# A change to a kernel

A Trainium2 kernel in Tile. Each change is traced through the code before it is run; then its result is given, and at the end why.

## The inputs

From the reference program:

~~~python
kernel_name = 'mk_decoder_preln_d2_seqx_r4_3b2358'
~~~

The reference program's inputs, by name, type and shape:

~~~text
x: float32 [16, 112, 512]
ctx_2048: float32 [16, 375, 512]
mask_BxSx4224_bf0: bool [16, 112, 1056]
L0_attn_weight_qkv: float32 [768, 512]
L0_attn_weight_proj: float32 [512, 512]
L0_xattn_ln_w: float32 [512]
L0_xattn_ln_b: float32 [512]
L0_xattn_wq: float32 [2048, 512]
L0_xattn_wq_scale: float32 []
L0_xattn_q_in_scale: float32 [512]
L0_xattn_wqx: float32 [2048, 512]
L0_xattn_wqx_scale: float32 []
L0_xattn_qx_in_scale: float32 [512]
L0_xattn_wk: float32 [1024, 512]
L0_xattn_wk_scale: float32 []
L0_xattn_k_in_scale: float32 [512]
L0_xattn_wv: float32 [1024, 512]
L0_xattn_wv_scale: float32 []
L0_xattn_v_in_scale: float32 [512]
L0_xattn_w_kv_x: float32 [2048, 512]
L0_xattn_qln_w: float32 [128]
L0_xattn_qln_b: float32 [128]
L0_xattn_kln_w: float32 [128]
L0_xattn_kln_b: float32 [128]
L0_xattn_qxln_w: float32 [128]
L0_xattn_qxln_b: float32 [128]
L0_xattn_kxln_w: float32 [128]
L0_xattn_kxln_b: float32 [128]
L0_xattn_wproj: float32 [512, 4096]
L0_xattn_proj_w_scale: float32 []
L0_xattn_proj_in_scale: float32 []
L0_xattn_proj_smooth: float32 [4096]
L0_ffn_gate_w: float32 [512, 8]
L0_ffn_w1: float32 [8, 512, 448]
L0_ffn_w2: float32 [8, 448, 512]
L0_ffn_w3: float32 [8, 512, 448]
L0_ffn_sw1: float32 [512, 448]
L0_ffn_sw2: float32 [448, 512]
L0_ffn_sw3: float32 [512, 448]
L0_ffn_expert_bias: float32 [8]
L1_attn_Wq: float32 [512, 512]
L1_attn_bq: float32 [512]
L1_attn_Wk: float32 [512, 512]
L1_attn_bk: float32 [512]
L1_attn_Wv: float32 [512, 512]
L1_attn_bv: float32 [512]
L1_attn_Wo: float32 [512, 512]
L1_attn_bo: float32 [512]
L1_xattn_wq: float32 [512, 512]
L1_xattn_wk: float32 [512, 512]
L1_xattn_wv: float32 [512, 512]
L1_xattn_wo: float32 [512, 512]
L1_ffn_W_up: float32 [2048, 512]
L1_ffn_W_gate: float32 [2048, 512]
L1_ffn_W_down: float32 [512, 2048]
~~~

## The kernel

This version passes the check below. Parts that the changes do not touch are left out, as marked.

~~~python
import math
from contextlib import ExitStack
import concourse.bass as bass
import concourse.tile as tile
from concourse import mybir
from concourse._compat import with_exitstack
from concourse.masks import make_identity
F32 = mybir.dt.float32
BF16 = mybir.dt.bfloat16
U16 = mybir.dt.uint16
AF = mybir.ActivationFunctionType
ALU = mybir.AluOpType
AX = mybir.AxisListType
PSUM = bass.MemoryType.PSUM
DRAM = bass.MemoryType.DRAM
P = 128
B, S, D = 16, 112, 512
SC = 375
CC = 125
NCH = 3
KC = D // P
GB = 4
NB = B // GB
NT = GB * S
E, HID = 8, 448
HC = 112
FQ = 4
SLOTS, SLOT = 4, 6144
NEG = -1.0e30
EPS = 1e-5
ROUND = 1.5 * 2.0**23
FP8_MAX = 448.0
V_LNW, V_LNB, V_INS, V_QLN, V_KLN, V_QXLN, V_KXLN, V_SMOOTH, V_BQ, V_BK, V_END = (
    0, 4, 8, 24, 26, 28, 30, 32, 64, 68, 72,
)
S_WQ, S_WK, S_WV, S_WQX, S_PIN, S_PW, S_END = 0, 1, 2, 3, 4, 5, 6
def bc(ap, shape):
    return ap.to_broadcast(shape)
class Ctx:
    pass
def chunks(slot, at, c, n, rows=P):
    return slot[:rows, at : at + c * n].rearrange("p (c n) -> p c n", c=c)
def row_stats(k, rows, t):
    nc, n = k.nc, len(rows)
    st = k.small.tile([t, n, 6], F32, tag="bn_st", name="bn_st")
    mv = k.small.tile([t, n, 2], F32, tag="bn_mv", name="bn_mv")
    rs = k.small.tile([t, n], F32, tag="bn_rs", name="bn_rs")
    for i, r in enumerate(rows):
        nc.vector.bn_stats(st[:, i, :], r)
        nc.vector.bn_aggr(mv[:, i, :], st[:, i, :])
    nc.scalar.activation(rs, mv[:, :, 1], AF.Sqrt, bias=k.eps[:t])
    nc.vector.reciprocal(rs, rs)
    return mv, rs
def normalize(k, dst, src, mv, rs, i):
    k.nc.vector.tensor_scalar(
        dst, src, mv[:, i, 0:1], rs[:, i : i + 1], ALU.subtract, ALU.mult
    )
def transposed(k, src, t):
    ps = k.psum.tile([P, KC, t], F32, tag="tr", name="ps_xt", bufs=2)
    for c in range(KC):
        k.nc.tensor.transpose(ps[:, c, :], src[:, c * P : (c + 1) * P], k.ident[:t, :t])
    return ps
def block_xt(k, wk, rows, t):
    nc = k.nc
    xt = wk.tile([P, KC, len(rows) * t], F32, tag="xt", name="xt", bufs=2)
    mv, rs = row_stats(k, rows, t)
    for i, r in enumerate(rows):
        xn = wk.tile([t, D], F32, tag="xn", name="xn", bufs=2)
        normalize(k, xn, r, mv, rs, i)
        nc.scalar.copy(xt[:, :, i * t : (i + 1) * t], transposed(k, xn, t))
    return xt
def softmax_rows(k, wk, ps, t, n, kk, scale, mask):
    nc = k.nc
    sc = wk.tile([t, n, kk], F32, tag="sm_s", name="sm_s", bufs=3)
    mx = k.small.tile([t, n], F32, tag="sm_m", name="sm_m")
    sm = k.small.tile([t, n], F32, tag="sm_d", name="sm_d")
# ... lines 77 to 80 left out
        src, scale = sc, 1.0
    else:
        src = ps
    nc.vector.tensor_reduce(mx, src, AX.X, ALU.max)
    nc.vector.tensor_tensor(sc, src, bc(mx.unsqueeze(2), [t, n, kk]), ALU.subtract)
    nc.scalar.activation(sc, sc, AF.Exp, scale=scale)
# ... lines 87 to 90 left out
def narrow_heads(k, wk, xt, t, ng, qw, q_evac, kw, k_evac, v_of, scale, mask):
    nc, n = k.nc, ng * t
    at = wk.tile([P, KC, GB * t], F32, tag="at", name="at", bufs=2)
    for g in range(KC):
        qp = k.psum.tile([P, 512], F32, tag="mm", name="ps_q", bufs=3)
# ... lines 96 to 99 left out
        qt = wk.tile([P, GB * t], F32, tag="qt", name="qt", bufs=2)
        q_evac(qt[:, :n], qp[:, :n], g)
        kp = k.psum.tile([P, 512], F32, tag="mm", name="ps_k", bufs=3)
# ... lines 103 to 113 left out
        for i in range(ng):
            tok = slice(i * t, (i + 1) * t)
            ps = k.psum.tile([t, 4, t], F32, tag="sc", name="ps_s", bufs=2)
            nc.tensor.matmul(ps, qt[:, tok], kd[:, :, tok], start=True, stop=True)
            pr = softmax_rows(k, wk, ps, t, 4, t, scale, mask)
            pt = k.psum.tile([t, 4, t], F32, tag="tr", name="ps_pt", bufs=2)
            for j in range(4):
                nc.tensor.transpose(pt[:, j, :], pr[:, j, :], k.ident[:t, :t])
            ptt = wk.tile([t, 4, t], F32, tag="ptt", name="ptt", bufs=2)
            nc.scalar.copy(ptt, pt)
            av = k.psum.tile([P, t], F32, tag="acc", name="ps_av", bufs=1)
# ... lines 125 to 131 left out
def out_rows(k, at, w, i, t, nk=KC):
    po = k.psum.tile([t, D], F32, tag="mm", name="ps_o", bufs=3)
    for c in range(nk):
        k.nc.tensor.matmul(
            po, at[:, c, i * t : (i + 1) * t], w[:, c, :], start=c == 0, stop=c == nk - 1
        )
    return po
def diagonals(k, pool, n):
    k.diag, k.n_diag = [], 0
    for i in range(2):
        kd = pool.tile([P, 4, n], F32, tag=f"kd{i}", name=f"kd{i}")
        k.nc.gpsimd.memset(kd, 0.0)
        k.diag.append(kd)
def stage_attn0(k):
    nc, slot = k.nc, k.slots["attn0", 0]
# ... lines 147 to 150 left out
    with k.tc.tile_pool(name="s1", bufs=1) as wk:
        mask = wk.tile([P, P], F32, tag="mask", name="mask")
# ... lines 153 to 162 left out
        diagonals(k, wk, GB * P)
        def keep(dst, src, *_):
            nc.scalar.copy(dst, src)
        def keep_k(dst, src, g, j):
            (nc.vector.tensor_copy if j % 2 else nc.scalar.copy)(dst, src)
        total = B * S // P
        rows = [k.x_rows[:, i, :] for i in range(total)]
        for i, row in enumerate(rows):
            nc.scalar.dma_start(out=row, in_=k.a["x_sb"][i * P : (i + 1) * P, :])
        for t0 in range(0, total, GB):
            ng = min(GB, total - t0)
            xt = block_xt(k, wk, rows[t0 : t0 + ng], P)
            vn = wk.tile([P, GB, P], F32, tag="vn", name="vn", bufs=2)
            for i in range(ng):
                pv = k.psum.tile([P, P], F32, tag="mm", name="ps_v", bufs=3)
# ... lines 178 to 198 left out
def load_residual(k):
    rows = k.x_dram.rearrange("(s b) d -> b s d", b=B)
    for b in range(B):
        k.nc.sync.dma_start(out=k.x[:, b, :], in_=rows[b])
def to_fp8(k, y, m, t):
    nc = k.nc
    nc.vector.tensor_scalar(y, y, FP8_MAX, -FP8_MAX, ALU.min, ALU.max)
    nc.vector.tensor_scalar(m.bitcast(U16), y.bitcast(U16), 0x7F80, None, ALU.bitwise_and)
    nc.vector.tensor_scalar(m, m, 2.0**-6, 1.5 * 2.0**20, ALU.max, ALU.mult)
    nc.vector.tensor_tensor(t, y, m, ALU.add)
    nc.vector.tensor_tensor(t, t, m, ALU.subtract)
def head_norm(k, wk, x, t, n):
    nc = k.nc
    mean = k.small.tile([t, n], F32, tag=f"hn_m{n}", name="hn_m")
    var = k.small.tile([t, n], F32, tag=f"hn_v{n}", name="hn_v")
    sq = wk.tile([t, n, P], F32, tag="sq", name="sq", bufs=1)
# ... lines 215 to 221 left out
    nc.gpsimd.tensor_tensor(x, x, bc(var.unsqueeze(2), [t, n, P]), ALU.mult)
def scaled_shift(k, dst, src, at):
    k.nc.scalar.activation(
        dst, src, AF.Identity, bias=k.vec[:, at + 1 : at + 2], scale=k.vec[:, at : at + 1]
    )
def project_heads(k, wk, av, acc, wp, h0, first, last):
    nc = k.nc
    y = wk.tile([P, 4, S], BF16, tag="cat_y", name="cat_y", bufs=2)
    m = wk.tile([P, 4, S], BF16, tag="cat_m", name="cat_m", bufs=2)
    t = wk.tile([P, 4, S], F32, tag="cat_t", name="cat_t", bufs=2)
    nc.vector.tensor_tensor(
        y, av, bc(k.r_smooth[:, h0 : h0 + 4].unsqueeze(2), [P, 4, S]), ALU.mult
    )
    to_fp8(k, y, m, t)
    for h in range(4):
        nc.tensor.matmul(
            acc, t[:, h, :], wp[:, h, :], start=first and h == 0, stop=last and h == 3
        )
def add_scaled(k, b, acc):
    k.nc.vector.scalar_tensor_tensor(
        k.x[:, b, :], acc, k.c_proj[:S], k.x[:, b, :], ALU.mult, ALU.add
    )
def stage_fp8_self(k):
    nc = k.nc
    slots = [k.slots["self", q] for q in range(4)]
    with k.tc.tile_pool(name="s2a", bufs=1) as wk:
        for b in range(B):
            z = k.x[:, b, :]
            for i in range(2):
                mv, rs = row_stats(k, [z], S)
                xn = wk.tile([S, D], F32, tag=f"xn{i}", name=f"xn{i}", bufs=2)
# ... lines 253 to 255 left out
            ln = wk.tile([P, KC, S], F32, tag="ln", name="ln", bufs=2)
# ... lines 257 to 260 left out
            y = wk.tile(sh, BF16, tag="xq_y", name="xq_y")
            m = wk.tile(sh, BF16, tag="xq_m", name="xq_m")
            xq = wk.tile(sh, F32, tag="xq", name="xq", bufs=2)
# ... lines 264 to 268 left out
            acc = k.psum.tile([S, D], F32, tag="acc", name="ps_acc", bufs=1)
            for q in range(4):
# ... lines 271 to 274 left out
                qk = wk.tile([S, 6, P], F32, tag="qk", name="qk", bufs=2)
                v = wk.tile([S, 2, P], F32, tag="v", name="v", bufs=2)
                pq = k.psum.tile([S, 512], F32, tag="mm", name="ps_q", bufs=3)
# ... lines 278 to 283 left out
                pkv = k.psum.tile([S, 4, P], F32, tag="mm", name="ps_kv", bufs=3)
# ... lines 285 to 297 left out
                qt = wk.tile([P, 4, S], F32, tag="qt", name="qt", bufs=2)
                kt = wk.tile([P, 2, S], F32, tag="kt", name="kt", bufs=2)
                for dst, h0, n, at in ((qt, 0, 4, V_QLN), (kt, 4, 2, V_KLN)):
                    ps = k.psum.tile([P, n, S], F32, tag="tr", name="ps_t", bufs=2)
# ... lines 302 to 304 left out
                ps = k.psum.tile([S, 4, S], F32, tag="sc", name="ps_s", bufs=2)
# ... lines 306 to 310 left out
                pt = k.psum.tile([S, 4, S], F32, tag="tr", name="ps_pt", bufs=2)
                for h in range(4):
                    nc.tensor.transpose(pt[:, h, :], pr[:, h, :], k.ident[:S, :S])
                ptt = wk.tile([S, 4, S], F32, tag="ptt", name="ptt", bufs=2)
                nc.scalar.copy(ptt, pt)
                av = k.psum.tile([P, 4, S], F32, tag="mm", name="ps_av", bufs=3)
# ... lines 317 to 325 left out
def exp_rows(k, dst, src, scale, sums):
    nc, t = k.nc, dst.shape[0]
    mx = k.small.tile([t, 1], F32, tag="ex_m", name="ex_m", bufs=4)
    nc.vector.tensor_reduce(mx, src, AX.X, ALU.max)
    nc.vector.tensor_scalar(mx, mx, -scale, None, ALU.mult)
    nc.scalar.activation(dst, src, AF.Exp, bias=mx, scale=scale, accum_out=sums)
def stage_fp8_cross(k):
    nc = k.nc
    slots = [k.slots["cross", q] for q in range(4)]
    scale = 1.0 / math.sqrt(P)
    with k.tc.tile_pool(name="s2b", bufs=1) as wk:
        for b in range(B):
            xq = wk.tile([P, KC, S], F32, tag="xq", name="xq", bufs=2)
            nc.sync.dma_start(out=xq, in_=k.xqx_dram[b])
            ct = wk.tile([P, KC, SC], F32, tag="ct", name="ct", bufs=2)
            nc.sync.dma_start(out=ct, in_=k.a["ctx_t"][b])
            acc = k.psum.tile([S, D], F32, tag="acc", name="ps_acc", bufs=1)
            for q in range(4):
# ... lines 344 to 346 left out
                qn = wk.tile([S, 4, P], F32, tag="qn", name="qn", bufs=2)
                kn = wk.tile([CC, 2 * NCH, P], F32, tag="kn", name="kn", bufs=2)
                vn = wk.tile([CC, NCH, 2, P], F32, tag="vn", name="vn", bufs=2)
                pq = k.psum.tile([S, 512], F32, tag="mm", name="ps_q", bufs=3)
# ... lines 351 to 356 left out
                for ch in range(NCH):
                    pkv = k.psum.tile([CC, 4, P], F32, tag="mm", name="ps_kv", bufs=3)
# ... lines 359 to 367 left out
                qt = wk.tile([P, 4, S], F32, tag="qt", name="qt", bufs=2)
                ps = k.psum.tile([P, 4, S], F32, tag="tr", name="ps_t", bufs=2)
# ... lines 370 to 372 left out
                kt = wk.tile([P, 2, SC], F32, tag="kt", name="kt", bufs=2)
                for g in range(2):
                    ps = k.psum.tile([P, NCH, CC], F32, tag="tr", name="ps_t", bufs=2)
# ... lines 376 to 380 left out
                sums = k.small.tile([S, 4], F32, tag="cx_s", name="cx_s")
                heads = []
                for h in range(4):
                    ps = k.psum.tile([S, SC], F32, tag="sc", name="ps_s", bufs=2)
                    nc.tensor.matmul(ps, qt[:, h, :], kt[:, h // 2, :], start=True, stop=True)
                    pr = wk.tile([S, SC], F32, tag="pr", name="pr", bufs=6)
                    exp_rows(k, pr, ps, scale, sums[:, h : h + 1])
                    heads.append(pr)
                nc.vector.reciprocal(sums, sums)
                for h in range(4):
                    nc.vector.tensor_scalar(
                        heads[h], heads[h], sums[:, h : h + 1], None, ALU.mult
                    )
                ptt = wk.tile([CC, NCH, 4, S], F32, tag="ptt", name="ptt", bufs=1)
                for ch in range(NCH):
                    pt = k.psum.tile([CC, 4, S], F32, tag="tr", name="ps_pt", bufs=2)
                    for h in range(4):
                        nc.tensor.transpose(
                            pt[:, h, :], heads[h][:, ch * CC : (ch + 1) * CC], k.ident[:S, :S]
                        )
                    nc.scalar.copy(ptt[:, ch], pt)
                av = k.psum.tile([P, 4, S], F32, tag="mm", name="ps_av", bufs=3)
                for g in range(2):
                    for ch in range(NCH):
# ... lines 405 to 408 left out
                        )
                project_heads(k, wk, av, acc, wp, 16 + 4 * q, q == 0, q == 3)
                if b == B - 1:
                    load_next(k)
            add_scaled(k, b, acc)
def gates(k, wk, xts, gt):
    nc = k.nc
    gw = wk.tile([P, KC, E], F32, tag="gw", name="gw")
    nc.sync.dma_start(out=gw, in_=k.a["L0_ffn_gate_w"].rearrange("(c p) e -> p c e", p=P))
    bias = wk.tile([S, E], F32, tag="gbias", name="gbias")
    nc.sync.dma_start(out=bias, in_=k.a["gate_bias"].partition_broadcast(S))
    sh = [S, B, E]
    new = lambda n: wk.tile(sh, F32, tag=n, name=n)
    one = lambda n: wk.tile([S, B], F32, tag=n, name=n)
    io, s, bs, eq, c, sel = (new(f"g_{n}") for n in ("io", "s", "bs", "eq", "c", "sel"))
    m, d = one("g_m"), one("g_d")
    nc.gpsimd.iota(
        io, pattern=[[0, B], [1, E]], base=0, channel_multiplier=0,
        allow_small_or_imprecise_dtypes=True,
    )
    ps = k.psum.tile(sh, F32, tag="acc", name="ps_g", bufs=1)
    for b in range(B):
        for c4 in range(KC):
            nc.tensor.matmul(
                ps[:, b, :], xts[:, c4, b * S : (b + 1) * S], gw[:, c4, :],
                start=c4 == 0, stop=c4 == KC - 1,
            )
    wide = lambda v: bc(v.unsqueeze(2), sh)
    nc.vector.tensor_reduce(m, ps, AX.X, ALU.max)
    nc.vector.tensor_tensor(s, ps, wide(m), ALU.subtract)
    nc.scalar.activation(s, s, AF.Exp)
    nc.vector.tensor_reduce(d, s, AX.X, ALU.add)
    nc.vector.reciprocal(d, d)
    nc.vector.tensor_tensor(s, s, wide(d), ALU.mult)
    nc.vector.tensor_tensor(bs, s, bc(bias.unsqueeze(1), sh), ALU.add)
    for i in range(2):
        nc.vector.tensor_reduce(m, bs, AX.X, ALU.max)
        nc.vector.tensor_tensor(eq, bs, wide(m), ALU.is_equal)
        nc.vector.scalar_tensor_tensor(c, eq, -64.0, io, ALU.mult, ALU.add)
        nc.vector.tensor_reduce(d, c, AX.X, ALU.min)
        nc.vector.tensor_tensor(eq, c, wide(d), ALU.is_equal)
        if i == 0:
            nc.vector.tensor_copy(sel, eq)
            nc.vector.scalar_tensor_tensor(bs, eq, NEG, bs, ALU.mult, ALU.add)
        else:
            nc.vector.tensor_tensor(sel, sel, eq, ALU.add)
    nc.vector.tensor_tensor(s, s, sel, ALU.mult)
    for g in range(NB):
        pt = k.psum.tile([E, NT], F32, tag="tr", name="ps_gt", bufs=2)
        for i in range(GB):
            nc.tensor.transpose(
                pt[:, i * S : (i + 1) * S], s[:, g * GB + i, :], k.ident[:S, :S]
            )
        nc.vector.tensor_copy(gt[:, g * NT : (g + 1) * NT], pt)
def stage_moe(k):
    nc = k.nc
    with k.tc.tile_pool(name="s3", bufs=1) as wk:
        xt = wk.tile([P, KC, B * S], F32, tag="xts", name="xts")
        for g in range(NB):
            rows = [k.x[:, g * GB + i, :] for i in range(GB)]
            mv, rs = row_stats(k, rows, S)
            for i in range(GB):
                b = g * GB + i
                xn = wk.tile([S, D], F32, tag="xn", name="xn", bufs=2)
                normalize(k, xn, rows[i], mv, rs, i)
                nc.scalar.copy(xt[:, :, b * S : (b + 1) * S], transposed(k, xn, S))
        pick = wk.tile([E, E, P], F32, tag="pick", name="pick")
        nc.gpsimd.memset(pick, 1.0)
        nc.gpsimd.affine_select(
            out=pick, in_=pick, pattern=[[-1, E], [0, P]], compare_op=ALU.is_equal, fill=0.0,
            base=0, channel_multiplier=1,
        )
        gt = wk.tile([E, B * S], F32, tag="gt", name="gt")
        for e in range(-1, E):
            slot = k.slots["expert", e]
            if e == 0:
                gates(k, wk, xt, gt)
            w1 = chunks(slot, 0, KC, HID)
            w3 = chunks(slot, KC * HID, KC, HID)
            w2 = chunks(slot, 2 * KC * HID, 4, D, HC)
            for g in range(NB):
                tok = slice(g * NT, (g + 1) * NT)
                xs = xt[:, :, tok]
                if e >= 0:
                    pg = k.psum.tile([P, NT], F32, tag="acc", name="ps_pg", bufs=1)
                    nc.tensor.matmul(pg, pick[:, e, :], gt[:, tok], start=True, stop=True)
                    xs = wk.tile([P, KC, NT], F32, tag="xs", name="xs", bufs=2)
                    nc.vector.tensor_tensor(
                        xs, xt[:, :, tok], bc(pg.unsqueeze(1), [P, KC, NT]), ALU.mult
                    )
                h = wk.tile([HC, 4, NT], F32, tag="h", name="h", bufs=2)
                for f in range(4):
                    cols = slice(f * HC, (f + 1) * HC)
                    p1 = k.psum.tile([HC, NT], F32, tag="sc", name="ps_1", bufs=2)
                    p3 = k.psum.tile([HC, NT], F32, tag="tr", name="ps_3", bufs=2)
                    for pp, w in ((p1, w1), (p3, w3)):
                        for c in range(KC):
                            nc.tensor.matmul(
                                pp, w[:, c, cols], xs[:, c, :], start=c == 0, stop=c == 3
                            )
                    sl = wk.tile([HC, NT], F32, tag="xn", name="sl", bufs=2)
                    nc.scalar.activation(sl, p1, AF.Silu)
                    nc.vector.tensor_tensor(h[:, f, :], sl, p3, ALU.mult)
                for i in range(GB):
                    b = g * GB + i
                    po = out_rows(k, h, w2, i, S, 4)
                    nc.vector.tensor_tensor(k.x[:, b, :], k.x[:, b, :], po, ALU.add)
            load_next(k)
def stage_attn1(k):
    nc = k.nc
    wq, wkk = (chunks(k.slots["attn1", 0], 2048 * i, KC, D) for i in range(2))
    wv, wo = (chunks(k.slots["attn1", 1], 2048 * i, KC, D) for i in range(2))
    root = 1.0 / math.sqrt(math.sqrt(32.0))
    with k.tc.tile_pool(name="s4", bufs=1) as wk:
        mask = wk.tile([S, S], F32, tag="mask", name="mask")
        nc.gpsimd.memset(mask, 0.0)
        nc.gpsimd.affine_select(
            out=mask, in_=mask, pattern=[[-1, S]], compare_op=ALU.is_ge, fill=NEG,
            base=0, channel_multiplier=1,
        )
        rows = wk.tile([S, 2, D], F32, tag="rows", name="rows")
        nc.sync.dma_start(out=rows, in_=k.a["attn1_rows"].partition_broadcast(S))
        diagonals(k, wk, NT)
        def q_evac(dst, src, g):
            nc.vector.tensor_scalar(
                dst, src, k.vec[:, V_BQ + g : V_BQ + g + 1], root, ALU.add, ALU.mult
            )
        def k_evac(dst, src, g, j):
            bias = k.vec[32 * j : 32 * j + 32, V_BK + g : V_BK + g + 1]
            nc.vector.tensor_scalar(dst, src, bias, root, ALU.add, ALU.mult)
        for g in range(NB):
            xt = block_xt(k, wk, [k.x[:, g * GB + i, :] for i in range(GB)], S)
            vn = wk.tile([S, GB, D], F32, tag="vn", name="vn")
            for i in range(GB):
                pv = out_rows(k, xt, wv, i, S)
                nc.vector.tensor_tensor(vn[:, i, :], pv, rows[:, 0, :], ALU.add)
            at = narrow_heads(
                k, wk, xt, S, GB,
                lambda c, h: wq[:, c, h * P : (h + 1) * P], q_evac,
                lambda c, h: wkk[:, c, h * P : (h + 1) * P], k_evac,
                lambda i, h, j: vn[:, i, h * P + 32 * j : h * P + 32 * j + 32],
                1.0, mask,
            )
            for i in range(GB):
                b = g * GB + i
                po = out_rows(k, at, wo, i, S)
                ob = wk.tile([S, D], F32, tag="ob", name="ob", bufs=2)
                nc.vector.tensor_tensor(ob, po, rows[:, 1, :], ALU.add)
                nc.gpsimd.tensor_tensor(k.x[:, b, :], k.x[:, b, :], ob, ALU.add)
    load_next(k)
    load_next(k)
def stage_cross1(k):
# ... lines 561 to 563 left out
    scale = 1.0 / math.sqrt(D)
    with k.tc.tile_pool(name="s5", bufs=1) as wk:
        for g in range(NB):
            xt = block_xt(k, wk, [k.x[:, g * GB + i, :] for i in range(GB)], S)
            qt = wk.tile([P, KC, NT], F32, tag="qt", name="qt")
            kt = wk.tile([P, KC, NT], F32, tag="kt", name="kt")
            for n, (dst, w) in enumerate(((qt, wq), (kt, wkk))):
                for f in range(KC):
                    pp = k.psum.tile([P, NT], F32, tag="mm", name="ps_p", bufs=3)
# ... lines 573 to 580 left out
            for i in range(GB):
                b = g * GB + i
                tok = slice(i * S, (i + 1) * S)
                ct = wk.tile([P, KC, SC], F32, tag="ct", name="ct", bufs=2)
                nc.sync.dma_start(out=ct, in_=k.a["ctx_t"][b])
                cn = wk.tile([CC, NCH, D], F32, tag="cn", name="cn", bufs=2)
# ... lines 587 to 589 left out
                vn = wk.tile([S, D], F32, tag="vn", name="vn", bufs=2)
                nc.scalar.copy(vn, out_rows(k, xt, wv, i, S))
                ps = k.psum.tile([S, SC + S], F32, tag="sc", name="ps_s", bufs=2)
# ... lines 593 to 600 left out
                pr = wk.tile([S, SC + S], F32, tag="pr", name="pr", bufs=2)
                sums = k.small.tile([S, 1], F32, tag="c1_s", name="c1_s")
# ... lines 603 to 605 left out
                pt = k.psum.tile([CC, 4, S], F32, tag="tr", name="ps_pt", bufs=2)
# ... lines 607 to 611 left out
                ptt = wk.tile([CC, 4, S], F32, tag="ptt", name="ptt", bufs=2)
                nc.scalar.copy(ptt[:, :NCH, :], pt[:, :NCH, :])
                nc.vector.tensor_copy(ptt[:S, NCH, :], pt[:S, NCH, :])
                av = k.psum.tile([P, KC, S], F32, tag="acc", name="ps_av", bufs=1)
# ... lines 616 to 624 left out
                at = wk.tile([P, KC, S], F32, tag="at", name="at", bufs=2)
# ... lines 626 to 629 left out
def stage_ffn(k):
    nc = k.nc
    slots = [k.slots["ffn", q] for q in range(FQ)]
    with k.tc.tile_pool(name="s6", bufs=1) as wk:
        sums = wk.tile([P, 3, FQ], F32, tag="sums", name="sums")
# ... lines 635 to 639 left out
        tot = wk.tile([P, 3], F32, tag="tot", name="tot")
        nc.vector.tensor_reduce(tot, sums, AX.X, ALU.add)
        ones = wk.tile([P, P], F32, tag="ones", name="ones")
        nc.gpsimd.memset(ones, 1.0)
        pt = k.psum.tile([P, 3], F32, tag="acc", name="ps_tot", bufs=1)
        nc.tensor.matmul(pt, ones, tot, start=True, stop=True)
        sc = wk.tile([P, 3], F32, tag="scale", name="scale")
        rc = wk.tile([P, 3], F32, tag="rscale", name="rscale")
        nc.vector.tensor_scalar(sc, pt, 1.0 / (4 * D * D), 1e-8, ALU.mult, ALU.add)
        nc.vector.reciprocal(rc, sc)
        def ternary(q, m):
            w = slots[q][:, 2048 * m : 2048 * (m + 1)]
            t = wk.tile([P, 2048], F32, tag="tern", name="tern", bufs=2)
            nc.vector.tensor_scalar(t, w, rc[:, m : m + 1], ROUND, ALU.mult, ALU.add)
            nc.vector.tensor_scalar(t, t, ROUND, 1.0, ALU.subtract, ALU.min)
            nc.vector.tensor_scalar(t, t, -1.0, sc[:, m : m + 1], ALU.max, ALU.mult)
            nc.gpsimd.tensor_tensor(t, t, w, ALU.subtract)
            nc.gpsimd.tensor_tensor(w, w, t, ALU.add)
        for g in range(NB):
            xt = block_xt(k, wk, [k.x[:, g * GB + i, :] for i in range(GB)], S)
            hs = []
            for q in range(FQ):
# ... lines 662 to 666 left out
                h = wk.tile([P, 4, NT], F32, tag="h", name="h", bufs=5)
                for f in range(4):
                    cols = slice(f * P, (f + 1) * P)
                    pu = k.psum.tile([P, NT], F32, tag="sc", name="ps_u", bufs=2)
                    pg = k.psum.tile([P, NT], F32, tag="tr", name="ps_g", bufs=2)
                    for pp, w in ((pu, wu), (pg, wg)):
                        for c in range(KC):
                            nc.tensor.matmul(
                                pp, w[:, c, cols], xt[:, c, :], start=c == 0, stop=c == 3
                            )
                    sl = wk.tile([P, NT], F32, tag="sl", name="sl", bufs=2)
                    nc.scalar.activation(sl, pu, AF.Silu)
                    nc.vector.tensor_tensor(h[:, f, :], sl, pg, ALU.mult)
                hs.append(h)
            if g == 0:
                for q in range(FQ):
                    ternary(q, 2)
            for i in range(GB):
                b = g * GB + i
                po = k.psum.tile([S, D], F32, tag="mm", name="ps_o", bufs=3)
                for q in range(FQ):
                    wd = chunks(slots[q], 4096, 4, D)
                    for f in range(4):
                        nc.tensor.matmul(
                            po, hs[q][:, f, i * S : (i + 1) * S], wd[:, f, :],
                            start=q == 0 and f == 0, stop=q == FQ - 1 and f == 3,
                        )
                xo = wk.tile([S, D], F32, tag="xo", name="xo", bufs=2)
                nc.vector.tensor_tensor(xo, po, k.x[:, b, :], ALU.add)
                nc.sync.dma_start(out=k.out[b], in_=xo)
def load_next(k):
    if not k.loads:
        return
    what, i = k.loads.pop(0)
    if what == "expert":
        pre, at = ("L0_ffn_w", i) if i >= 0 else ("L0_ffn_sw", slice(None))
        w1, w2, w3 = (k.a[f"{pre}{n}"][at] for n in (1, 2, 3))
        parts = [
            w1.rearrange("(c p) n -> p c n", p=P),
            w3.rearrange("(c p) n -> p c n", p=P),
            w2.rearrange("(c p) n -> p c n", p=HC),
        ]
    else:
        w = k.a[f"{what}_w"][i]
        n = w.shape[-1]
        parts = [w[:, at : min(at + 2048, n)] for at in range(0, n, 2048)]
    slot = k.wpool.tile([P, SLOT], F32, tag="slot", name=f"w_{what}", bufs=SLOTS)
    at = 0
    for src in parts:
        rows, n = src.shape[0], src.free_size()
        dst = slot[:rows, at : at + n]
        if len(src.shape) == 3:
            dst = dst.rearrange("p (c n) -> p c n", c=src.shape[1])
        k.nc.sync.dma_start(out=dst, in_=src)
        at += n
    k.slots[what, i] = slot
LOADS = (
    [("attn0", 0)]
    + [("self", q) for q in range(4)]
    + [("cross", q) for q in range(4)]
    + [("expert", e) for e in range(-1, E)]
    + [(what, i) for what in ("attn1", "cross1") for i in range(2)]
    + [("ffn", q) for q in range(FQ)]
)
STAGES = (
# ... lines 732 to 735 left out
def program(ctx: ExitStack, tc: tile.TileContext, a, out):
    nc = tc.nc
    k = Ctx()
    k.tc, k.nc, k.a, k.out, k.slots, k.loads = tc, nc, a, out, {}, list(LOADS)
    const = ctx.enter_context(tc.tile_pool(name="const", bufs=1))
    k.wpool = ctx.enter_context(tc.tile_pool(name="weights", bufs=1))
    k.small = ctx.enter_context(tc.tile_pool(name="small", bufs=3))
    k.psum = ctx.enter_context(tc.tile_pool(name="psum", bufs=1, space=PSUM))
    dram = ctx.enter_context(tc.tile_pool(name="dram", bufs=1, space=DRAM))
    k.x_dram = dram.tile([B * S, D], F32, tag="x_dram", name="x_dram")
    k.xqx_dram = dram.tile([B, P, KC, S], F32, tag="xqx_dram", name="xqx_dram")
    k.ident = const.tile([P, P], F32, tag="ident", name="ident")
    make_identity(nc, k.ident)
    k.eps = const.tile([P, 1], F32, tag="eps", name="eps")
    nc.gpsimd.memset(k.eps, EPS)
    k.vec = const.tile([P, V_END], F32, tag="vec", name="vec")
    nc.scalar.dma_start(out=k.vec, in_=a["vecs"])
    k.scal = const.tile([P, S_END], F32, tag="scal", name="scal")
    nc.scalar.dma_start(out=k.scal, in_=a["scalars"].partition_broadcast(P))
    k.r_ins = const.tile([P, 16], F32, tag="r_ins", name="r_ins")
    nc.vector.reciprocal(k.r_ins, k.vec[:, V_INS : V_INS + 16])
    k.r_smooth = const.tile([P, 32], F32, tag="r_smooth", name="r_smooth")
    nc.vector.reciprocal(k.r_smooth, k.vec[:, V_SMOOTH : V_SMOOTH + 32])
    k.c_proj = const.tile([P, 1], F32, tag="c_proj", name="c_proj")
    nc.vector.tensor_tensor(
        k.c_proj, k.scal[:, S_PIN : S_PIN + 1], k.scal[:, S_PW : S_PW + 1], ALU.mult
    )
    k.x_rows = const.tile([P, B, D], F32, tag="x", name="x")
    k.x = k.x_rows[:S]
    for _ in range(SLOTS):
        load_next(k)
    for stage in STAGES:
        stage(k)
def laid_out(i):
    import numpy as np
    c = np.ascontiguousarray
    def kxm(w):
        n, kk = w.shape
        return w.T.reshape(kk // P, P, n).transpose(1, 0, 2)
    def pack(*parts):
        return np.concatenate([w.reshape(P, -1) for w in parts], axis=1)
    qkv = i["L0_attn_weight_qkv"].reshape(4, 192, D)
    q0, k0, v0 = (qkv[:, lo:hi].reshape(-1, D) for lo, hi in ((0, 128), (128, 160), (160, 192)))
    wkv, wproj = i["L0_xattn_w_kv_x"], i["L0_xattn_wproj"]
    up, gate, down = (i[f"L1_ffn_W_{n}"] for n in ("up", "gate", "down"))
    def four(w, q):
        n = w.shape[0] // 4
        return w[n * q : n * (q + 1)]
    def self_w(q):
        return pack(
            kxm(four(i["L0_xattn_wq"], q)), kxm(four(i["L0_xattn_wk"], q)),
            kxm(four(i["L0_xattn_wv"], q)), kxm(wproj[:, 512 * q : 512 * (q + 1)]),
        )
    def cross_w(q):
        kv = np.concatenate([four(wkv[:1024], q), four(wkv[1024:], q)])
        at = 2048 + 512 * q
        return pack(kxm(four(i["L0_xattn_wqx"], q)), kxm(kv), kxm(wproj[:, at : at + 512]))
    def ffn_w(q):
        return pack(kxm(four(up, q)), kxm(four(gate, q)), kxm(down[:, 512 * q : 512 * (q + 1)]))
    cols = [i["L0_xattn_ln_w"], i["L0_xattn_ln_b"]]
    cols += [i[f"L0_xattn_{n}_in_scale"] for n in ("q", "k", "v", "qx")]
    cols += [i[f"L0_xattn_{n}ln_{x}"] for n in ("q", "k", "qx", "kx") for x in "wb"]
    cols += [i["L0_xattn_proj_smooth"], i["L1_attn_bq"], i["L1_attn_bk"]]
    scalars = ("wq_scale", "wk_scale", "wv_scale", "wqx_scale", "proj_in_scale", "proj_w_scale")
    got = {
        "x_sb": i["x"].transpose(1, 0, 2).reshape(B * S, D),
        "ctx_2048": i["ctx_2048"],
        "ctx_t": i["ctx_2048"].transpose(0, 2, 1).reshape(B, KC, P, SC).transpose(0, 2, 1, 3),
        "attn0_w": pack(kxm(q0), kxm(k0), kxm(v0), kxm(i["L0_attn_weight_proj"]))[None],
        "self_w": np.stack([self_w(q) for q in range(4)]),
        "cross_w": np.stack([cross_w(q) for q in range(4)]),
        "ffn_w": np.stack([ffn_w(q) for q in range(FQ)]),
        "vecs": np.concatenate([v.reshape(-1, P).T for v in cols], axis=1),
        "scalars": np.stack([i[f"L0_xattn_{n}"].reshape(()) for n in scalars])[None],
        "gate_bias": i["L0_ffn_expert_bias"][None],
        "attn1_rows": np.stack([i["L1_attn_bv"], i["L1_attn_bo"]])[None],
    }
    for what, names in (("attn1", "Wq Wk Wv Wo"), ("cross1", "wq wk wv wo")):
        w = [kxm(i[f"L1_{what.replace('cross', 'xattn')[:-1]}_{n}"]) for n in names.split()]
        got[f"{what}_w"] = np.stack([pack(*w[:2]), pack(*w[2:])])
    for n in ("gate_w", "w1", "w2", "w3", "sw1", "sw2", "sw3"):
        got[f"L0_ffn_{n}"] = i[f"L0_ffn_{n}"]
    return {n: c(v) for n, v in got.items()}
def kernel(**inputs):
    import numpy as np
    import concourse.bacc as bacc
    from concourse.bass_utils import run_bass_kernel_spmd
    arrays = laid_out({n: np.asarray(v) for n, v in inputs.items()})
    nc = bacc.Bacc("TRN2", target_bir_lowering=False, num_devices=1)
    a = {
        n: nc.dram_tensor(f"in_{n}", v.shape, mybir.dt.from_np(v.dtype), kind="ExternalInput").ap()
        for n, v in arrays.items()
    }
    out = nc.dram_tensor("out", (B, S, D), F32, kind="ExternalOutput").ap()
    with tile.TileContext(nc) as tc:
        program(tc, a, out)
    r = run_bass_kernel_spmd(nc, [{f"in_{n}": v for n, v in arrays.items()}], core_ids=[0])
    return r.results[0]["out"]
~~~

## The check

Each version is built for the chip and then run in the instruction-level simulator with its race detector on. The run must end, and the outputs must be finite and agree with the reference within bounds. A version can fail by a data race, a semaphore race, a deadlock, NaN or inf, wrong values, a read of memory that it has not written, or a refusal by the build. The simulator fills memory that was never written with NaN and refuses most reads of bytes that still belong to an earlier tile. Tile gives a tile its slot at its first write; tiles of one tag take their slots in the order in which the code first writes them, while other ready work may be reordered; a deadlock over slots is found when the kernel is built. The race detector takes semaphore waits and drains, with what follows from them, as order. Queue order serves between TensorE's matmuls and transposes, except in the row-tile case below; on another engine it does not order a compute instruction's write after an earlier compute instruction's read, whatever the distance. It also counts as data races, when nothing orders them, two engines on one PSUM bank and 32-partition quadrant, reads included; two matmuls from different row tiles of one tiling mode into one bank and quadrant; and two Pool instructions in which different Q7 cores both read or both write the same 16 partitions, the cores being counted from each operand's start partition. A wait on an engine's compute instruction covers its earlier compute instructions. Most reads of SBUF or PSUM bytes last written under another tensor's name are refused, padding included.

## Change 1, to the kernel above

~~~diff
--- before.py
+++ after.py
@@ -8,6 +8,7 @@
 F32 = mybir.dt.float32
 BF16 = mybir.dt.bfloat16
 U16 = mybir.dt.uint16
+I32 = mybir.dt.int32
 AF = mybir.ActivationFunctionType
 ALU = mybir.AluOpType
 AX = mybir.AxisListType
@@ -24,6 +25,8 @@
 NT = GB * S
 E, HID = 8, 448
 HC = 112
+MW = 2 * KC * HID + 4 * D
+MT = (2 * B * S + E * (P - 1)) // P
 FQ = 4
 SLOTS, SLOT = 4, 6144
 NEG = -1.0e30
@@ -411,7 +414,7 @@
                 if b == B - 1:
                     load_next(k)
             add_scaled(k, b, acc)
-def gates(k, wk, xts, gt):
+def gates(k, wk, xts):
     nc = k.nc
     gw = wk.tile([P, KC, E], F32, tag="gw", name="gw")
     nc.sync.dma_start(out=gw, in_=k.a["L0_ffn_gate_w"].rearrange("(c p) e -> p c e", p=P))
@@ -420,7 +423,7 @@
     sh = [S, B, E]
     new = lambda n: wk.tile(sh, F32, tag=n, name=n)
     one = lambda n: wk.tile([S, B], F32, tag=n, name=n)
-    io, s, bs, eq, c, sel = (new(f"g_{n}") for n in ("io", "s", "bs", "eq", "c", "sel"))
+    io, s, bs, c = (new(f"g_{n}") for n in ("io", "s", "bs", "c"))
     m, d = one("g_m"), one("g_d")
     nc.gpsimd.iota(
         io, pattern=[[0, B], [1, E]], base=0, channel_multiplier=0,
@@ -441,25 +444,187 @@
     nc.vector.reciprocal(d, d)
     nc.vector.tensor_tensor(s, s, wide(d), ALU.mult)
     nc.vector.tensor_tensor(bs, s, bc(bias.unsqueeze(1), sh), ALU.add)
+    hot, gate = [], []
     for i in range(2):
         nc.vector.tensor_reduce(m, bs, AX.X, ALU.max)
-        nc.vector.tensor_tensor(eq, bs, wide(m), ALU.is_equal)
-        nc.vector.scalar_tensor_tensor(c, eq, -64.0, io, ALU.mult, ALU.add)
+        nc.vector.tensor_tensor(c, bs, wide(m), ALU.is_equal)
+        nc.vector.scalar_tensor_tensor(c, c, -64.0, io, ALU.mult, ALU.add)
         nc.vector.tensor_reduce(d, c, AX.X, ALU.min)
+        eq, g = new(f"g_eq{i}"), one(f"g_g{i}")
         nc.vector.tensor_tensor(eq, c, wide(d), ALU.is_equal)
         if i == 0:
-            nc.vector.tensor_copy(sel, eq)
             nc.vector.scalar_tensor_tensor(bs, eq, NEG, bs, ALU.mult, ALU.add)
-        else:
-            nc.vector.tensor_tensor(sel, sel, eq, ALU.add)
-    nc.vector.tensor_tensor(s, s, sel, ALU.mult)
-    for g in range(NB):
-        pt = k.psum.tile([E, NT], F32, tag="tr", name="ps_gt", bufs=2)
-        for i in range(GB):
-            nc.tensor.transpose(
-                pt[:, i * S : (i + 1) * S], s[:, g * GB + i, :], k.ident[:S, :S]
-            )
-        nc.vector.tensor_copy(gt[:, g * NT : (g + 1) * NT], pt)
+        nc.vector.tensor_tensor(c, s, eq, ALU.mult)
+        nc.vector.tensor_reduce(g, c, AX.X, ALU.add)
+        hot.append(eq)
+        gate.append(g)
+    return hot, gate
+def prefix(k, wk, x, n, tag):
+    step, i = 1, 0
+    while step < n:
+        y = wk.tile(list(x.shape), F32, tag=f"{tag}{i % 2}", name=tag)
+        k.nc.vector.tensor_copy(y[:, :step], x[:, :step])
+        k.nc.vector.tensor_tensor(y[:, step:], x[:, step:], x[:, : n - step], ALU.add)
+        x, step, i = y, 2 * step, i + 1
+    return x
+def routes(k, wk, hot, gate):
+    nc = k.nc
+    sh = [S, B, E]
+    new = lambda n, shape, dt=F32: wk.tile(shape, dt, tag=n, name=n)
+    sel = new("g_c", sh)
+    nc.vector.tensor_tensor(sel, hot[0], hot[1], ALU.add)
+    lower, ones = new("lower", [S, S]), new("ones", [S, S])
+    nc.gpsimd.memset(ones, 1.0)
+    nc.gpsimd.affine_select(
+        out=lower, in_=ones, pattern=[[1, S]], compare_op=ALU.is_gt, fill=0.0,
+        base=0, channel_multiplier=-1,
+    )
+    within = k.psum.tile(sh, F32, tag="acc", name="ps_w", bufs=1)
+    nc.tensor.matmul(within, lower, sel, start=True, stop=True)
+    rank = new("g_s", sh)
+    nc.vector.tensor_copy(rank, within)
+    per_b = k.psum.tile(sh, F32, tag="acc", name="ps_b", bufs=1)
+    nc.tensor.matmul(per_b, ones, sel, start=True, stop=True)
+    tot = new("g_tot", sh)
+    nc.vector.tensor_copy(tot, per_b)
+    cum = prefix(k, wk, tot, B, "g_cum")
+    nc.vector.tensor_tensor(rank[:, 1:], rank[:, 1:], cum[:, : B - 1], ALU.add)
+    steps = new("g_st", [S, B])
+    nc.gpsimd.iota(
+        steps, pattern=[[P, B]], base=0, channel_multiplier=0, allow_small_or_imprecise_dtypes=True
+    )
+    over = new("g_over", [S, E, B])
+    nc.vector.tensor_tensor(
+        over, bc(cum[:, B - 1].unsqueeze(2), [S, E, B]), bc(steps.unsqueeze(1), [S, E, B]),
+        ALU.is_gt,
+    )
+    nt = new("g_nt", [S, E])
+    nc.vector.tensor_reduce(nt, over, AX.X, ALU.add)
+    end = prefix(k, wk, nt, E, "g_end")
+    first = new("g_first", [S, E])
+    nc.vector.tensor_tensor(first, end, nt, ALU.subtract)
+    tiles = new("g_ti", [S, MT])
+    nc.gpsimd.iota(
+        tiles, pattern=[[1, MT]], base=0, channel_multiplier=0, allow_small_or_imprecise_dtypes=True
+    )
+    past = new("g_past", [1, MT, E])
+    nc.vector.tensor_tensor(
+        past, bc(tiles[:1].unsqueeze(2), [1, MT, E]), bc(end[:1].unsqueeze(1), [1, MT, E]), ALU.is_ge
+    )
+    exp_f, exp_i = new("g_ef", [1, MT]), new("g_ei", [1, MT], I32)
+    nc.vector.tensor_reduce(exp_f, past, AX.X, ALU.add)
+    nc.vector.tensor_scalar(exp_i, exp_f, E - 1.0, None, ALU.min)
+    lane = new("g_lane", [S, P])
+    nc.gpsimd.iota(
+        lane, pattern=[[1, P]], base=0, channel_multiplier=0, allow_small_or_imprecise_dtypes=True
+    )
+    token = new("g_tok", [S, B])
+    nc.gpsimd.iota(
+        token, pattern=[[S, B]], base=0, channel_multiplier=1, allow_small_or_imprecise_dtypes=True
+    )
+    tab = k.psum.tile([P, 2, MT], F32, tag="acc", name="ps_tab", bufs=1)
+    slots = []
+    for i in range(2):
+        r, f, t, pos = (new(f"g_{n}{i}", [S, B]) for n in "rftp")
+        w = new("g_bs", sh)
+        nc.vector.tensor_tensor(w, hot[i], rank, ALU.mult)
+        nc.vector.tensor_reduce(r, w, AX.X, ALU.add)
+        nc.vector.tensor_tensor(w, hot[i], bc(first.unsqueeze(1), sh), ALU.mult)
+        nc.vector.tensor_reduce(f, w, AX.X, ALU.add)
+        nc.vector.tensor_scalar(t, r, -63.5, 1.0 / P, ALU.add, ALU.mult)
+        nc.vector.tensor_scalar(t, t, ROUND, ROUND, ALU.add, ALU.subtract)
+        nc.vector.scalar_tensor_tensor(pos, t, -float(P), r, ALU.mult, ALU.add)
+        nc.vector.tensor_tensor(t, t, f, ALU.add)
+        slot = new(f"g_slot{i}", [S, B], I32)
+        nc.vector.scalar_tensor_tensor(slot, t, float(P), pos, ALU.mult, ALU.add)
+        slots.append(slot)
+        what = new(f"g_what", [S, B, 2, MT])
+        at = what[:, :, 0, :]
+        nc.vector.tensor_tensor(
+            at, bc(t.unsqueeze(2), [S, B, MT]), bc(tiles.unsqueeze(1), [S, B, MT]), ALU.is_equal
+        )
+        for n, v in ((1, gate[i]), (0, token)):
+            nc.vector.tensor_tensor(
+                what[:, :, n, :], at, bc(v.unsqueeze(2), [S, B, MT]), ALU.mult
+            )
+        for g in range(NB):
+            place = wk.tile([S, GB, P], F32, tag="place", name="place", bufs=2)
+            nc.vector.tensor_tensor(
+                place, bc(pos[:, g * GB : (g + 1) * GB].unsqueeze(2), [S, GB, P]),
+                bc(lane.unsqueeze(1), [S, GB, P]), ALU.is_equal,
+            )
+            for j in range(GB):
+                b = g * GB + j
+                nc.tensor.matmul(
+                    tab, place[:, j, :], what[:, b], start=i == 0 and b == 0,
+                    stop=i == 1 and b == B - 1,
+                )
+    idx, weight = new("g_idx", [P, MT], I32), new("g_w", [P, MT])
+    nc.vector.tensor_copy(idx, tab[:, 0, :])
+    nc.vector.tensor_copy(weight, tab[:, 1, :])
+    return idx, weight, slots, exp_i
+def gather(k, dst, src, idx):
+    k.nc.gpsimd.indirect_dma_start(
+        out=dst, out_offset=None, in_=src, in_offset=bass.IndirectOffsetOnAxis(ap=idx, axis=0)
+    )
+def moe_weights(slot):
+    return (
+        chunks(slot, 0, KC, HID), chunks(slot, KC * HID, KC, HID),
+        chunks(slot, 2 * KC * HID, 4, D, HC),
+    )
+def shared_expert(k, wk, xt, g):
+    nc = k.nc
+    w1, w3, w2 = moe_weights(k.slots["shared", 0])
+    tok = slice(g * NT, (g + 1) * NT)
+    hs = []
+    for f in range(4):
+        cols = slice(f * HC, (f + 1) * HC)
+        p1 = k.psum.tile([HC, NT], F32, tag="sc", name="ps_1", bufs=2)
+        p3 = k.psum.tile([HC, NT], F32, tag="mm", name="ps_3", bufs=3)
+        for pp, w in ((p1, w1), (p3, w3)):
+            for c in range(KC):
+                nc.tensor.matmul(pp, w[:, c, cols], xt[:, c, tok], start=c == 0, stop=c == 3)
+        sl = wk.tile([P, NT], F32, tag="sl", name="sl", bufs=2)
+        h = wk.tile([P, NT], F32, tag="h", name="h", bufs=5)
+        nc.scalar.activation(sl[:HC], p1, AF.Silu)
+        nc.vector.tensor_tensor(h[:HC], sl[:HC], p3, ALU.mult)
+        hs.append(h)
+    for i in range(GB):
+        b = g * GB + i
+        po = k.psum.tile([S, D], F32, tag="mm", name="ps_o", bufs=3)
+        for f in range(4):
+            nc.tensor.matmul(
+                po, hs[f][:HC, i * S : (i + 1) * S], w2[:, f, :], start=f == 0, stop=f == 3
+            )
+        nc.vector.tensor_tensor(k.x[:, b, :], k.x[:, b, :], po, ALU.add)
+def expert_tile(k, wk, j, slot, idx, weight):
+    nc = k.nc
+    w1, w3, w2 = moe_weights(slot)
+    xg = wk.tile([P, D], F32, tag="row", name="xg", bufs=5)
+    gather(k, xg, k.xn_dram, idx[:, j : j + 1])
+    xt = wk.tile([P, KC, P], F32, tag="xgt", name="xgt", bufs=2)
+    nc.scalar.copy(xt, transposed(k, xg, P))
+    p1 = k.psum.tile([P, HID], F32, tag="sc", name="ps_1", bufs=2)
+    p3 = k.psum.tile([P, HID], F32, tag="mm", name="ps_3", bufs=3)
+    for pp, w in ((p1, w1), (p3, w3)):
+        for c in range(KC):
+            nc.tensor.matmul(pp, xt[:, c, :], w[:, c, :], start=c == 0, stop=c == 3)
+    gate = weight[:, j : j + 1]
+    sl = wk.tile([P, HID], F32, tag="sl", name="sl", bufs=2)
+    h = wk.tile([P, HID], F32, tag="h", name="h", bufs=5)
+    nc.scalar.activation(sl, p1, AF.Silu, scale=gate)
+    nc.vector.scalar_tensor_tensor(h, p3, gate, sl, ALU.mult, ALU.mult)
+    ps = k.psum.tile([HC, 4, P], F32, tag="tr", name="ps_ht", bufs=2)
+    for f in range(4):
+        nc.tensor.transpose(ps[:, f, :], h[:, f * HC : (f + 1) * HC], k.ident)
+    ht = wk.tile([HC, 4, P], F32, tag="ht", name="ht", bufs=2)
+    nc.vector.tensor_copy(ht, ps)
+    po = k.psum.tile([P, D], F32, tag="mm", name="ps_y", bufs=3)
+    for f in range(4):
+        nc.tensor.matmul(po, ht[:, f, :], w2[:, f, :], start=f == 0, stop=f == 3)
+    y = wk.tile([P, D], F32, tag="row", name="y", bufs=5)
+    nc.scalar.copy(y, po)
+    nc.scalar.dma_start(out=k.y_dram[j * P : (j + 1) * P, :], in_=y)
 def stage_moe(k):
     nc = k.nc
     with k.tc.tile_pool(name="s3", bufs=1) as wk:
@@ -469,51 +634,31 @@
             mv, rs = row_stats(k, rows, S)
             for i in range(GB):
                 b = g * GB + i
-                xn = wk.tile([S, D], F32, tag="xn", name="xn", bufs=2)
+                xn = wk.tile([P, D], F32, tag="row", name="xn", bufs=5)[:S]
                 normalize(k, xn, rows[i], mv, rs, i)
+                nc.scalar.dma_start(out=k.xn_dram[b * S : (b + 1) * S, :], in_=xn)
                 nc.scalar.copy(xt[:, :, b * S : (b + 1) * S], transposed(k, xn, S))
-        pick = wk.tile([E, E, P], F32, tag="pick", name="pick")
-        nc.gpsimd.memset(pick, 1.0)
-        nc.gpsimd.affine_select(
-            out=pick, in_=pick, pattern=[[-1, E], [0, P]], compare_op=ALU.is_equal, fill=0.0,
-            base=0, channel_multiplier=1,
-        )
-        gt = wk.tile([E, B * S], F32, tag="gt", name="gt")
-        for e in range(-1, E):
-            slot = k.slots["expert", e]
-            if e == 0:
-                gates(k, wk, xt, gt)
-            w1 = chunks(slot, 0, KC, HID)
-            w3 = chunks(slot, KC * HID, KC, HID)
-            w2 = chunks(slot, 2 * KC * HID, 4, D, HC)
-            for g in range(NB):
-                tok = slice(g * NT, (g + 1) * NT)
-                xs = xt[:, :, tok]
-                if e >= 0:
-                    pg = k.psum.tile([P, NT], F32, tag="acc", name="ps_pg", bufs=1)
-                    nc.tensor.matmul(pg, pick[:, e, :], gt[:, tok], start=True, stop=True)
-                    xs = wk.tile([P, KC, NT], F32, tag="xs", name="xs", bufs=2)
-                    nc.vector.tensor_tensor(
-                        xs, xt[:, :, tok], bc(pg.unsqueeze(1), [P, KC, NT]), ALU.mult
-                    )
-                h = wk.tile([HC, 4, NT], F32, tag="h", name="h", bufs=2)
-                for f in range(4):
-                    cols = slice(f * HC, (f + 1) * HC)
-                    p1 = k.psum.tile([HC, NT], F32, tag="sc", name="ps_1", bufs=2)
-                    p3 = k.psum.tile([HC, NT], F32, tag="tr", name="ps_3", bufs=2)
-                    for pp, w in ((p1, w1), (p3, w3)):
-                        for c in range(KC):
-                            nc.tensor.matmul(
-                                pp, w[:, c, cols], xs[:, c, :], start=c == 0, stop=c == 3
-                            )
-                    sl = wk.tile([HC, NT], F32, tag="xn", name="sl", bufs=2)
-                    nc.scalar.activation(sl, p1, AF.Silu)
-                    nc.vector.tensor_tensor(h[:, f, :], sl, p3, ALU.mult)
-                for i in range(GB):
-                    b = g * GB + i
-                    po = out_rows(k, h, w2, i, S, 4)
-                    nc.vector.tensor_tensor(k.x[:, b, :], k.x[:, b, :], po, ALU.add)
+        hot, gate = gates(k, wk, xt)
+        idx, weight, slots, expert = routes(k, wk, hot, gate)
+        for g in range(NB // 2):
+            shared_expert(k, wk, xt, g)
+        for j in range(MT):
+            e = nc.sync.value_load(expert[:, j : j + 1], min_val=0, max_val=E - 1)
+            slot = k.wpool.tile([P, SLOT], F32, tag="slot", name="w_expert", bufs=SLOTS)
+            nc.sync.dma_start(
+                out=slot[:, : MW], in_=k.a["moe_w"][bass.ds(e, 1)].rearrange("o p n -> (o p) n")
+            )
+            expert_tile(k, wk, j, slot, idx, weight)
+        for g in range(NB // 2, NB):
+            shared_expert(k, wk, xt, g)
+        for _ in range(3):
             load_next(k)
+        for b in range(B):
+            for slot in slots:
+                y = wk.tile([P, D], F32, tag="row", name="yg", bufs=5)[:S]
+                gather(k, y, k.y_dram, slot[:, b : b + 1])
+                nc.vector.tensor_tensor(k.x[:, b, :], k.x[:, b, :], y, ALU.add)
+        load_next(k)
 def stage_attn1(k):
     nc = k.nc
     wq, wkk = (chunks(k.slots["attn1", 0], 2048 * i, KC, D) for i in range(2))
@@ -698,33 +843,21 @@
     if not k.loads:
         return
     what, i = k.loads.pop(0)
-    if what == "expert":
-        pre, at = ("L0_ffn_w", i) if i >= 0 else ("L0_ffn_sw", slice(None))
-        w1, w2, w3 = (k.a[f"{pre}{n}"][at] for n in (1, 2, 3))
-        parts = [
-            w1.rearrange("(c p) n -> p c n", p=P),
-            w3.rearrange("(c p) n -> p c n", p=P),
-            w2.rearrange("(c p) n -> p c n", p=HC),
-        ]
-    else:
-        w = k.a[f"{what}_w"][i]
-        n = w.shape[-1]
-        parts = [w[:, at : min(at + 2048, n)] for at in range(0, n, 2048)]
+    w = k.a[f"{what}_w"][i]
+    n = w.shape[-1]
+    parts = [w[:, at : min(at + 2048, n)] for at in range(0, n, 2048)]
     slot = k.wpool.tile([P, SLOT], F32, tag="slot", name=f"w_{what}", bufs=SLOTS)
     at = 0
     for src in parts:
-        rows, n = src.shape[0], src.free_size()
-        dst = slot[:rows, at : at + n]
-        if len(src.shape) == 3:
-            dst = dst.rearrange("p (c n) -> p c n", c=src.shape[1])
-        k.nc.sync.dma_start(out=dst, in_=src)
+        n = src.shape[1]
+        k.nc.sync.dma_start(out=slot[:, at : at + n], in_=src)
         at += n
     k.slots[what, i] = slot
 LOADS = (
     [("attn0", 0)]
     + [("self", q) for q in range(4)]
     + [("cross", q) for q in range(4)]
-    + [("expert", e) for e in range(-1, E)]
+    + [("shared", 0)]
     + [(what, i) for what in ("attn1", "cross1") for i in range(2)]
     + [("ffn", q) for q in range(FQ)]
 )
@@ -743,6 +876,8 @@
     k.psum = ctx.enter_context(tc.tile_pool(name="psum", bufs=1, space=PSUM))
     dram = ctx.enter_context(tc.tile_pool(name="dram", bufs=1, space=DRAM))
     k.x_dram = dram.tile([B * S, D], F32, tag="x_dram", name="x_dram")
+    k.xn_dram = dram.tile([B * S, D], F32, tag="xn_dram", name="xn_dram")
+    k.y_dram = dram.tile([MT * P, D], F32, tag="y_dram", name="y_dram")
     k.xqx_dram = dram.tile([B, P, KC, S], F32, tag="xqx_dram", name="xqx_dram")
     k.ident = const.tile([P, P], F32, tag="ident", name="ident")
     make_identity(nc, k.ident)
@@ -813,8 +948,13 @@
     for what, names in (("attn1", "Wq Wk Wv Wo"), ("cross1", "wq wk wv wo")):
         w = [kxm(i[f"L1_{what.replace('cross', 'xattn')[:-1]}_{n}"]) for n in names.split()]
         got[f"{what}_w"] = np.stack([pack(*w[:2]), pack(*w[2:])])
-    for n in ("gate_w", "w1", "w2", "w3", "sw1", "sw2", "sw3"):
-        got[f"L0_ffn_{n}"] = i[f"L0_ffn_{n}"]
+    def expert_w(w1, w3, w2):
+        w2 = np.pad(w2.reshape(4, HC, D).transpose(1, 0, 2), ((0, P - HC), (0, 0), (0, 0)))
+        return pack(kxm(w1.T), kxm(w3.T), w2)
+    w1, w2, w3, sw1, sw2, sw3 = (i[f"L0_ffn_{n}"] for n in ("w1", "w2", "w3", "sw1", "sw2", "sw3"))
+    got["L0_ffn_gate_w"] = i["L0_ffn_gate_w"]
+    got["shared_w"] = expert_w(sw1, sw3, sw2)[None]
+    got["moe_w"] = np.stack([expert_w(w1[e], w3[e], w2[e]) for e in range(E)])
     return {n: c(v) for n, v in got.items()}
 def kernel(**inputs):
     import numpy as np
~~~

### Trace

1. Hunks in order.
 - Constants: `I32`, `MW = 2 * KC * HID + 4 * D` = 3584 + 2048 = 5632, `MT` = (3584 + 1016) // 128 = 35.
 - `gates`: returns per-choice one-hots and gates; no `gt`, no transposes; new tags `g_eq0/1`, `g_g0/1`.
 - New `prefix`, `routes`: VectorE arithmetic, iotas, PSUM tag "acc" three times, tags `place` and `g_what`; outputs `idx`, `weight`, `slots`, `exp_i`.
 - New `gather`, `moe_weights`, `shared_expert`, `expert_tile`: PSUM tags "sc", "mm", "tr"; SBUF tags "row", "sl", "h", "xgt", "ht"; DRAM `xn_dram`, `y_dram`.
 - `stage_moe`: shared groups 0 and 1, then 35 expert tiles each allocating weights tag "slot", then shared groups 2 and 3, three `load_next`, combination gathers, one more `load_next`.
 - `load_next` and `LOADS`: nine "expert" entries become one ("shared", 0).
 - DRAM tiles and the host layout `shared_w`, `moe_w`.

2. Tile count. Can the experts need more than 35 tiles? The sum of ceil(c_e/128) with total 3584 over eight experts is at most floor((3584 + 8·127)/128) = floor(35.94) = 35. `MT` covers the worst case. Tiles past the last used one take expert `min(8, 7)` = 7, within `max_val=E - 1`.

3. Routing arithmetic. `t = (r - 63.5)/128`, rounded by `ROUND`: r = 0 gives -0.496, rounding to 0; r = 127 gives 0.496, to 0; r = 128 gives 0.504, to 1. So `t` = floor(r/128) and `pos` = r - 128t. `lower` keeps a 1 where column minus partition is greater than 0, so the product counts earlier partitions only: an exclusive rank. `rank[:, 1:] += cum[:, :B-1]` adds the earlier batches. Each routed token gets one distinct slot.

4. `tab` holds 2·35·4 = 280 bytes per partition, one bank, and one accumulation group: `start=i == 0 and b == 0`, stop at the last of 32 matmuls. The first covers all 128 partitions and 70 columns. Only one start clears bits. Unused slots come out as 0, so the gather index is 0 and the weight 0; the resulting rows are finite and never selected by `slots`. This closes.

5. First writers. Is every row of `y_dram` written before a gather? `k.y_dram[j * P : (j + 1) * P, :]` covers 35·128 rows for j = 0..34. `xn_dram` is written for b = 0..15, all 1792 rows. Both are Tile tiles, so the framework tracks their dependencies. `moe_w` has 5632 columns and w2 has HC = 112 rows, padded to 128 on the host; `chunks(slot, 3584, 4, D, HC)` ends at 5632.

6. New operands. Indirect gathers issue from GpSimd into SBUF, the engine the Trainium skill's DMA page assigns to indirect transfers. PSUM operands are read by VectorE and ScalarE only; `scalar_tensor_tensor(h, p3, gate, sl, ...)` has one PSUM tensor. PSUM shapes: [128, 448], [112, 4, 128] and [128, 512] fp32 each fit 2 KiB.

7. SBUF space in s3, bytes per partition. xts 28672, row 5·2048 = 10240, h 5·1792 = 8960, sl 3584, xgt 4096, ht 4096, `g_what` 4480, place 4096, the rest of the gates and routes tiles about 9700 with `past` at 1120. That is about 77.9 KB. Weights take 4·24576 = 98304 and x 32768. The sum is about 209000 against about 212800; printed constants add about 1.1 KB and the printed small-pool tags about 1.5 KB. Roughly 1.2 KB remains. The total is close but no excess appears.

8. Weight slots: who holds the four "slot" buffers when expert tile 0 is first written? Before the change, `LOADS` was attn0, self×4, cross×4, expert×9, and so on. The change shortens the list, but the pops in earlier stages are not altered.
 - `program` pops `SLOTS` = 4: attn0, self 0, 1, 2.
 - `stage_fp8_self` begins with `k.slots["self", q] for q in range(4)`, so self 3 has been popped by then: at least 5.
 - `stage_fp8_cross` begins with `k.slots["cross", q] for q in range(4)`, so at least 9 pops precede it. Some of these calls sit in left-out lines, but those lookups force this minimum.
 - Inside its q loop stands `if b == B - 1:` / `load_next(k)`, unchanged: four calls for q = 0..3 at b = 15.
 So at least 13 entries are popped on entry to `stage_moe`: numbers 10 to 13 are ("shared", 0), ("attn1", 0), ("attn1", 1), ("cross1", 0).

9. Are those four still live there? The cross weights leave their slots after their last use in b = 15, and the four new loads take them in order, ahead of `w_expert` in the tag. Attn1 weights are read only in `stage_attn1`, and cross1 weights only in `stage_cross1`. The shared weights are read by `shared_expert` for groups 0, 1 and again 2, 3. All four buffers are thus occupied, and the first write `out=slot[:, : MW]` of expert tile 0 needs a fifth.

10. Could reordering free the shared buffer early? Groups 2 and 3 do not depend on expert data, so might they run ahead? Their `p1` uses tag "sc" and `ps_3` tag "mm", the same tags as `expert_tile`, and come after it in the code. Tiles of one tag are first written in code order. Expert tile 0's `p1` is written by a matmul that reads `w[:, c, :]` from the missing slot. So group 2's `p1` waits for expert tile 0's `p1`, which waits for a slot; the shared slot waits for groups 2 and 3.

11. Could attn1 free one instead? Its transposes and projections use PSUM tags "tr" and "mm", behind the expert tiles in the same order, and its rows `k.x` depend on the combination adds, which gather from `y_dram`. That chain also waits on the expert tiles. Cross1 lies further on. No holder can release, so the cycle closes on every schedule.

12. A count check on the new list: 1+4+4+1+4+4 = 18. The four calls in `stage_moe` and two in `stage_attn1` after 13 make 19, and the surplus returns at `if not k.loads`. The four calls in `stage_moe` match the list only if shared were the sole entry preloaded, which the cross loop contradicts.

13. Ranking. The tight SBUF sum is possible trouble but adds up below the limit on printed lines. The slot cycle is certain: four buffers held by shared, attn1 0, attn1 1 and cross1 0, with `w_expert` asking for one before any of them can be released. The forecast is a deadlock over slots, found when the kernel is built.

Verdict before the run: it deadlocks (chance of passing: 4 in 100).

### Result

The version deadlocked.

~~~text
DeadlockException: Deadlock detected!
Tile w_expert_17750 (needed by I-17751, InstDMACopy from kernel.py::648) is waiting for a slot of tag 'slot' of pool 'weights' (bufs=4); all of that tag's slots are held by w_attn1_16835, w_attn1_16981, w_cross1_17127, w_shared_16688.
If the tiles on a line above must be live at the same time, raise bufs= for their tag or give some of them another tag.
  line 970, in kernel: with tile.TileContext(nc) as tc:
~~~

## Trying a fix

Steps 8 to 11 found it: `w_expert_17750` is expert tile 0's buffer, and the holders `w_shared_16688`, `w_attn1_16835`, `w_attn1_16981` and `w_cross1_17127` are the four loads popped by `stage_fp8_cross` at `b == B - 1`. Only the shared load belongs there.

~~~diff
--- before.py
+++ after.py
@@ -412,5 +412,5 @@
                         )
                 project_heads(k, wk, av, acc, wp, 16 + 4 * q, q == 0, q == 3)
-                if b == B - 1:
+                if b == B - 1 and q == 0:
                     load_next(k)
             add_scaled(k, b, acc)
~~~

Ten entries are popped before `stage_moe`, so shared holds one slot and the experts rotate through three. The stage's four calls then load both attn1 and both cross1 entries, reaching 14; four ffn entries remain, two for `stage_attn1` and two likely for `stage_cross1`. The last load can take shared's slot. Remaining risks are the narrow SBUF total, 35 loaded register values and faults in the routing that the deadlock hid. Chance of passing: 82 in 100.

The patched version passed the check.

The run confirms that the patch cures the slot cycle and that routing, gathers and space pass the check; the patched version was not run on a chip. The change stays whole. "Only the shared load belongs there" is stricter than this cycle demands: by the rule below, one buffer left to the experts would already break it, though no such version was run. Given up are the early loads of both attn1 entries and ("cross1", 0), which `stage_moe` now issues behind the expert tiles. The forecast's two calls in `stage_cross1` rest on left-out lines, and it says likely. No other printed place needs mending.

## Why change 1 failed

Rule, from the check's text: tiles of one tag are first written in code order, so a tile that needs a buffer can only wait for a holder whose last use does not itself wait on that tile.

Before the change the same four calls loaded expert entries -1 to 2. The loop read them in that order, with one `load_next(k)` after each, so each later load could take the buffer of an entry already read.

On a chip. The build stops while the instructions are being ordered, so no program exists and nothing reaches a chip.

The trace in hindsight. Steps 8 to 11 decided it, and they hold. Step 3 is loose in "Each routed token gets one distinct slot": each token has two choices, so it gets two, one per tile in `slots`. Step 8 took its minimum of nine pops from the lookups in `stage_fp8_self` and `stage_fp8_cross`, since some calls are left out; the message's holders fit exactly nine. Step 7's space sum left the fit in some doubt. The patched version keeps every buffer size and passes, which settles that doubt, and in the simulator the routing, the gathers and the first writes too.

To carry over. When a shortened load list keeps its old prefetch calls, list which entries hold the tag's buffers at the first new allocation, and check that at least one holder's last read does not wait on that allocation.
